# A change to a kernel

A Trainium2 kernel in raw Bass. Each change is traced through the code before it is run; then its result is given, and at the end why.

## The inputs

From the reference program:

~~~python
kernel_name = 'mk_gnn_preln_d2_gnn_r8_6061e9'
~~~

The reference program's inputs, by name, type and shape:

~~~text
x: float32 [6250, 128]
src: int32 [106250]
dst: int32 [106250]
edge_attr_16: float32 [106250, 16]
edge_attr_32: float32 [106250, 32]
L0_gnn_W_src: float32 [128, 128]
L0_gnn_b_src: float32 [128]
L0_gnn_W_dst: float32 [128, 128]
L0_gnn_b_dst: float32 [128]
L0_gnn_W_v: float32 [128, 128]
L0_gnn_b_v: float32 [128]
L1_gnn_W_node: float32 [128, 128]
L1_gnn_fc1: float32 [32, 128]
L1_gnn_b1: float32 [128]
L1_gnn_fc2: float32 [128, 128]
L1_gnn_b2: float32 [128]
L1_gnn_fc3: float32 [128, 128]
L1_gnn_b3: float32 [128]
L1_gnn_W_sh: float32 [16, 128]
L1_gnn_aW1: float32 [160, 128]
L1_gnn_ab1: float32 [128]
L1_gnn_aW2: float32 [128, 128]
L1_gnn_ab2: float32 [128]
L1_gnn_aW3: float32 [128, 8]
L1_gnn_ab3: float32 [8]
L1_gnn_W_out: float32 [128, 128]
~~~

## The kernel

This version passes the check below. Parts that the changes do not touch are left out, as marked.

~~~python
from contextlib import ExitStack
import concourse.bass as bass
from concourse import mybir
F32 = mybir.dt.float32
BF16 = mybir.dt.bfloat16
I32 = mybir.dt.int32
ALU = mybir.AluOpType
ACT = mybir.ActivationFunctionType
AX_X = mybir.AxisListType.X
RMAX = bass.bass_isa.ReduceOp.max
RADD = bass.bass_isa.ReduceOp.add
P = 128
N = 6250
E = 106250
C = 128
# ... lines 16 to 18 left out
IT = 512
TJ = IT // P
NI = (E + NB * (IT - 1)) // IT
OFF_MAX = -(-E // IT) * IT
EQ = -(-(OFF_MAX + IT) // P)
EP = EQ * P
SEL_DVE = 3
HEADS = 8
EA = 32
SH = 16
# ... lines 29 to 33 left out
U = 8
R = 4
LAPS = NI // U
assert NI % U == 0 and NBT % 2 == 0 and (OFF_MAX + IT) <= EP
def item(lap, u, d=0, turn=U):
    v = u + d
    return (lap + v // turn) * turn + v % turn, v % turn, lap + v // turn
def after(i, n):
    return not isinstance(i, int) or i >= n
def ring(s, lap):
    return s % R, lap * (U // R) + s // R
def exists(i, count):
    return not isinstance(i, int) or 0 <= i < count
def hold(eng, passed, *waits):
    for sem, n in waits:
# ... lines 49 to 51 left out
    for lap in (-1, 0):
# ... lines 53 to 57 left out
    for lap in (turns - 1, turns):
        for u in range(turn):
            step(lap, u)
def build(nc, x, src_pad, dst_pad, ea32, ea16, w0cat, b0cat, w1cat, fc1, b1, fc2, b2, fc3, b3, w_sh,
          aw1e, ab1, aw2, ab2, aw3, ab3, w_out, out):
    top = ExitStack()
    with top:
        def sb(name, shape, dt, stack=top):
            return stack.enter_context(nc.sbuf_tensor(name, shape, dt))
        def ps(name, shape, dt=F32, stack=top):
            return stack.enter_context(nc.psum_tensor(name, shape, dt))
        def sem(name, stack=top):
            return stack.enter_context(nc.semaphore(name))
        sp_passed = sem("sp_passed")
        pool_passed = sem("pool_passed")
        def dram(name, shape, dt):
            return nc.dram_tensor(name, shape, dt).ap()
        pen_d = dram("pen_d", [EP], BF16)
        low_d = dram("low_d", [EP], BF16)
        pair_d = dram("pair_d", [EP, 2], F32)
        items_d = dram("items_d", [NI, 4], I32)
# ... lines 79 to 84 stand in the diff
        iota_col = sb("iota_col", [P, 2], F32)
# ... lines 86 to 89 left out
        H = sb("H", [P, NBT, C], F32)
# ... lines 91 to 98 left out
            def link(ins):
                chain[1] += 1
                ins.then_inc(chain[0], 1)
                eng.wait_ge(chain[0], chain[1])
# ... lines 103 to 121 left out
        def index_pass():
            st = ExitStack()
            with st:
                before = sb("before", [P, EQ], I32, st)
# ... lines 126 to 153 left out
                with nc.Block() as block:
# ... lines 155 to 173 left out
                    def _(pool):
                        nc.gpsimd.memset(ident[:, :], 0.0).then_inc(s_const, 1)
                        pool.wait_ge(s_const, 1)
                        nc.gpsimd.affine_select(out=ident[:, :], in_=ident[:, :], compare_op=ALU.not_equal, fill=1.0,
                                                base=0, pattern=[[-1, P]], channel_multiplier=1).then_inc(s_const, 1)
                        nc.gpsimd.iota(iota_row[:, :], [[1, P]], base=0, channel_multiplier=0,
                                       allow_small_or_imprecise_dtypes=True).then_inc(s_const, 1)
                        nc.gpsimd.iota(iota_col[:, :], [[P, 2]], base=0, channel_multiplier=1,
                                       allow_small_or_imprecise_dtypes=True).then_inc(s_const, 1)
                        nc.gpsimd.memset(ones[:, :], 1.0).then_inc(s_const, 1)
                        nc.gpsimd.memset(table[:, :, :], 0).then_inc(s_const, 1)
                    @block.tensor
                    def _(pe):
                        pe.wait_ge(s_const, 6)
                        pe.wait_ge(s_count, NBT)
                        nc.tensor.matmul(total[:, :], ones[:, :], count[:, :], start=True, stop=True).then_inc(s_total, 1)
                    @block.vector
                    def _(dve):
                        chain = [0]
                        def link(ins):
                            chain[0] += 1
                            ins.then_inc(s_chain, 1)
                            dve.wait_ge(s_chain, chain[0])
# ... lines 197 to 225 left out
                        for g in range(2):
# ... lines 227 to 233 left out
                            link(nc.vector.tensor_reduce(off, gx, AX_X, ALU.add))
                            link(nc.vector.scalar_tensor_tensor(out=off, in0=me, scalar=float(IT), in1=off,
                                                                op0=ALU.mult, op1=ALU.add))
                            link(nc.vector.tensor_scalar(table[:, g, 0:1], off, float(OFF_MAX), None, ALU.min))
# ... lines 238 to 243 stand in the diff
                pre = f"n{layer}_"
# ... lines 245 to 250 left out
                rest = sb(pre + "rest", [P, 2, C], F32, st)
# ... lines 252 to 268 left out
                with nc.Block() as block:
# ... lines 270 to 308 left out
                    def _(pool):
                        pool.wait_ge(s_h, 1)
                        def step(lap, u):
                            i, s, _ = item(lap, u, 0, 2)
                            if not exists(i, NBT):
                                return
                            if after(i, 2):
                                pool.wait_ge(s_tp, i - 1)
                            nc.gpsimd.tensor_copy(h_b[:, s, :], H[:, bass.ds(i, 1), :].rearrange("p n c -> p (n c)")).then_inc(s_hb, 1)
                        run_items(pool, step, NBT // 2, 2)
                    @block.scalar
                    def _(act):
                        norm_scalar(act, stats, s_var, s_root)
                        def step(lap, u):
                            i, s, _ = item(lap, u, 0, 2)
                            if not exists(i, NBT):
                                return
                            act.wait_ge(s_tp, i + 1)
                            if after(i, 2):
                                act.wait_ge(s_pp, i - 1)
                            nc.scalar.activation(h_t[:, s, :], tp[s][:, :], ACT.Copy).then_inc(s_ht, 1)
                        run_items(act, step, NBT // 2, 2)
                    @block.vector
                    def _(dve):
# ... lines 333 to 359 left out
                        def step(lap, u):
# ... lines 361 to 375 left out
                            nc.vector.tensor_tensor(rest[:, s, :], part, hi, ALU.subtract).then_inc(s_step, 1)
                            dve.wait_ge(s_step, i * 3 + 2)
                            nc.vector.tensor_copy(mid, rest[:, s, :]).then_inc(s_step, 1)
                            dve.wait_ge(s_step, i * 3 + 3)
                            nc.vector.tensor_tensor(lo, rest[:, s, :], mid, ALU.subtract).then_inc(s_split, 1)
                        run_items(dve, step, NBT // 2, 2)
        def layer0_edges():
            st = ExitStack()
            with st:
                sidx = [sb(f"l0_sidx{k}", [P, TJ], I32, st) for k in range(U)]
                G = sb("l0_G", [P, R, TJ, 2 * C], F32, st)
                lo_t = sb("l0_lo", [P, R, IT], BF16, st)
                pen_t = sb("l0_pen", [P, R, IT], BF16, st)
                fd_t = sb("l0_fd", [P, R, 3 * C], BF16, st)
                pair_t = sb("l0_pair", [P, R, TJ, 2], F32, st)
                ends_t = sb("l0_ends", [P, R, TJ], F32, st)
                oht = sb("l0_oht", [P, R, IT], BF16, st)
                e_t = sb("l0_e", [P, R, IT + 1], F32, st)
                q_t = sb("l0_q", [P, 2, IT], F32, st)
                w_t = sb("l0_w", [P, 2, IT], F32, st)
# ... lines 396 to 399 left out
                sel = sb("l0_sel", [P, 2, TJ, P], F32, st)
# ... lines 401 to 405 left out
                ldi = [sem(f"l0_ldi{k}", st) for k in range(U)]
# ... lines 407 to 431 left out
                with nc.Block() as block:
                    @block.sync
                    def _(sp):
# ... lines 435 to 443 left out
                        def rows(lap, u, d):
# ... lines 445 to 458 left out
                            sp.dma_start(pair_t[:, g, :, :], pair_d[bass.ds(off, IT), :].rearrange("(p j) k -> p j k", j=TJ)).then_inc(ld[g], 16)
# ... lines 460 to 464 left out
                    def _(pool):
                        def select(lap, u, d):
                            i, s, _ = item(lap, u, d)
                            if not exists(i, NI):
                                return
                            hold(pool, pool_passed, (pairs_done, 2 * (i + 1)))
                            if after(i, 2):
                                hold(pool, pool_passed, (accp_ready, i - 1))
                            for j in range(SEL_DVE, TJ):
                                nc.gpsimd.tensor_scalar(sel[:, s % 2, j, :], iota_row[:, :], ends_t[:, s % R, j:j + 1], None,
                                                        ALU.is_equal).then_inc(sel_pool, 1)
                        def gather(lap, u, d):
                            i, s, lp = item(lap, u, d)
                            if not exists(i, NI):
                                return
                            g, _ = ring(s, lp)
                            if after(i, R):
                                hold(pool, pool_passed, (v_ready, i - R + 1))
                            hold(pool, pool_passed, (ldi[s], 16 * (lp + 1)))
                            for j in range(TJ):
                                nc.gpsimd.indirect_dma_start(
                                    out=G[:, g, j, :], out_offset=None, in_=rows_d[0][:, :],
# ... lines 487 to 493 stand in the diff
                        def front(lap, u, d):
                            i, s, lp = item(lap, u, d)
# ... lines 496 to 498 left out
                            g, gl = ring(s, lp)
                            pe.wait_ge(gat[g], 16 * TJ * (gl + 1))
                            pe.wait_ge(ld[g], 64 * (gl + 1))
                            pe.wait_ge(oht_ready, i + 1)
# ... lines 503 to 509 stand in the diff
                            for k in range(3):
# ... lines 511 to 516 stand in the diff
                                last = nc.tensor.matmul(vv[:, j, :], G[:, g, j, C:2 * C], ident[:, :], is_transpose=True,
                                                        start=(j == 0), stop=(j == TJ - 1), skip_group_check=True)
                            last.then_inc(v_ready, 1)
                        def turn(lap, u, d):
# ... lines 521 to 537 left out
                        def collect(lap, u, d):
# ... lines 539 to 542 left out
                            pe.wait_ge(sel_dve, i + 1)
                            pe.wait_ge(sel_pool, (TJ - SEL_DVE) * (i + 1))
# ... lines 545 to 547 left out
                            for j in range(TJ):
                                last = nc.tensor.matmul(accp[:, :], sel[:, b, j, :], sr_e[:, b, j, :],
                                                        start=(j == 0), stop=(j == TJ - 1))
# ... lines 551 to 558 stand in the diff
                        act.wait_ge(zeroed, 5)
                        def bring(lap, u, d):
# ... lines 561 to 566 left out
                            nc.scalar.activation(e_t[:, s % R, 1:IT + 1], A[s % 2][:, :], ACT.Copy).then_inc(a_copied, 1)
# ... lines 568 to 582 left out
                        def evacuate(lap, u, d):
# ... lines 584 to 589 left out
                            for k in range(2):
                                act.wait_ge(srt_ready, 2 * i + k + 1)
                                nc.scalar.activation(sr_e[:, b, 2 * k:2 * k + 2, :], sr_p[k][:, :, :],
# ... lines 593 to 600 stand in the diff
                        for t in (acc0, e_t[:, :, :], q_t[:, :, :], s_t[:, :, :], r_t[:, :, :]):
                            nc.vector.memset(t, 0.0).then_inc(zeroed, 1)
                        dve.wait_ge(zeroed, 5)
                        def onehot(lap, u, d):
                            i, s, lp = item(lap, u, d)
                            if not exists(i, NI):
                                return
                            g, gl = ring(s, lp)
                            dve.wait_ge(ld[g], 64 * (gl + 1))
                            if after(i, R):
                                dve.wait_ge(a_ready, i - R + 1)
                                dve.wait_ge(sel_pool, (TJ - SEL_DVE) * (i - R + 1))
                                dve.wait_ge(sel_dve, i - R + 1)
                            nc.vector.tensor_scalar(oht[:, g, :], lo_t[:, g, :], iota_col[:, 0:1], None,
                                                    ALU.is_equal).then_inc(oht_ready, 1)
                            mine = base_bc[:, bass.ds(i, 1)].to_broadcast([P, TJ])
                            nc.vector.tensor_tensor(local[:, bass.ds(i * TJ, TJ)], pair_t[:, g, :, 0], mine,
                                                    ALU.subtract).then_inc(pairs_done, 1)
                            nc.vector.tensor_tensor(ends_t[:, g, :], pair_t[:, g, :, 1], mine,
                                                    ALU.subtract).then_inc(pairs_done, 1)
                        def maximum(lap, u, d):
                            i, s, lp = item(lap, u, d)
                            if not exists(i, NI):
                                return
                            b = s % 2
                            g, gl = ring(s, lp)
# ... lines 627 to 643 left out
                        def sums(lap, u, d):
# ... lines 645 to 659 left out
                            nc.vector.tensor_tensor_scan(s_t[:, b, :], c_t[:, b, :], w_t[:, b, :],
                                                         s_t[:, 1 - b, IT - 1:IT], ALU.mult, ALU.add).then_inc(s_ready, 1)
                            dve.wait_ge(wv_ready, i + 1)
                            nc.vector.tensor_tensor_scan(r_t[:, b, :], c_t[:, b, :], wv_t[:, b, :],
                                                         r_t[:, 1 - b, IT - 1:IT], ALU.mult, ALU.add).then_inc(r_ready, 1)
                        def select(lap, u, d):
                            i, s, _ = item(lap, u, d)
                            if not exists(i, NI):
                                return
                            dve.wait_ge(pairs_done, 2 * (i + 1))
                            if after(i, 2):
                                dve.wait_ge(accp_ready, i - 1)
                            nc.vector.tensor_tensor(sel[:, s % 2, 0:SEL_DVE, :],
                                                    iota_row[:, :].unsqueeze(1).to_broadcast([P, SEL_DVE, P]),
                                                    ends_t[:, s % R, 0:SEL_DVE].unsqueeze(2).to_broadcast([P, SEL_DVE, P]),
                                                    ALU.is_equal).then_inc(sel_dve, 1)
                        def add(lap, u, d):
                            i, s, _ = item(lap, u, d)
                            if not exists(i, NI):
                                return
                            at = dve.value_load(items_row[0:1, bass.ds(i * 4 + 2, 1)], min_val=0, max_val=NB * 2 * C)
                            dve.wait_ge(accp_ready, i + 1)
                            if after(i, 1):
                                dve.wait_ge(acc_done, i)
                            mine = acc0[:, bass.ds(at, 2 * C)]
                            nc.vector.tensor_tensor(mine, mine, accp[:, :], ALU.add).then_inc(acc_done, 1)
                        def step(lap, u):
# ... lines 687 to 694 stand in the diff
            with st:
                sidx = [sb(f"l1_sidx{k}", [P, TJ], I32, st) for k in range(U)]
# ... lines 697 to 704 stand in the diff
                h2_t = sb("l1_h2", [P, 2, IT], F32, st)
# ... lines 706 to 723 stand in the diff
                A1 = ps("l1_A1", [P, IT], F32, st)
                H2 = ps("l1_H2", [P, IT], F32, st)
                A2 = ps("l1_A2", [P, IT], F32, st)
                SC = ps("l1_SC", [P, TJ, C], F32, st)
# ... lines 728 to 736 stand in the diff
                store = [sem(f"l1_store{k}", st) for k in range(R)]
                oht_ready = sem("l1_oht_ready", st)
                h1p = sem("l1_h1_product", st)
# ... lines 740 to 752 left out
                msg_ready = sem("l1_msg_ready", st)
# ... lines 754 to 770 stand in the diff
                                return
                            off = sp.value_load(items_row[0:1, bass.ds(i * 4, 1)], min_val=0, max_val=OFF_MAX)
                            g, gl = ring(s, lp)
                            if after(i, U):
                                hold(sp, sp_passed, (gat[g], 16 * TJ * (gl + 1 - U // R)))
                            sp.dma_start(sidx[s][:, :], src_pad[bass.ds(off, IT)].rearrange("(p j) -> p j", j=TJ)).then_inc(ldi[s], 16)
                        def rows(lap, u, d):
                            i, s, lp = item(lap, u, d)
# ... lines 779 to 781 left out
                            off = sp.value_load(items_row[0:1, bass.ds(i * 4, 1)], min_val=0, max_val=OFF_MAX)
                            row = sp.value_load(items_row[0:1, bass.ds(i * 4 + 1, 1)], min_val=0, max_val=NB * P)
                            if after(i, R):
                                hold(sp, sp_passed,
                                     (a1p, i - R + 1),
                                     (h1p, i - R + 1),
# ... lines 788 to 795 stand in the diff
                        run_items(sp, step)
                    @block.gpsimd
                    def _(pool):
                        def step(lap, u):
                            i, s, lp = item(lap, u, 4)
# ... lines 801 to 808 left out
                            for j in range(TJ):
                                nc.gpsimd.indirect_dma_start(
                                    out=G[:, g, j, :], out_offset=None, in_=rows_d[1][:, :],
                                    in_offset=bass.IndirectOffsetOnAxis(ap=sidx[s][:, j:j + 1], axis=0)).then_inc(gat[g], 16)
# ... lines 813 to 830 stand in the diff
                                pe.wait_ge(a1s, i)
                            av = A1[:, :].rearrange("p (e j) -> p j e", j=TJ)
                            for j in range(TJ):
                                nc.tensor.matmul(av[:, j, :], G[:, g, j, C:2 * C], ident[:, :], is_transpose=True,
                                                 start=(j == 0), stop=False, skip_group_check=True)
# ... lines 836 to 842 stand in the diff
                            if not exists(i, NI):
# ... lines 844 to 848 left out
                            nc.tensor.matmul(H2[:, :], w_fc2[:, :], h1_t[:, b, :], start=True, stop=True).then_inc(h2p, 1)
# ... lines 850 to 852 left out
                            nc.tensor.matmul(A2[:, :], w_aw2[:, :], a1_t[:, b, :], start=True, stop=True).then_inc(a2p, 1)
                        def third(lap, u, d):
# ... lines 855 to 861 left out
                            nc.tensor.matmul(SC[:, :, :], ones3[:, :], b3_3[:, :, :], start=True, stop=False,
                                             skip_group_check=True)
                            hv = h2_t[:, b, :].rearrange("p (e j) -> p j e", j=TJ)
                            sv = sh_t[:, s % R, :].rearrange("p (e j) -> p j e", j=TJ)
                            a2v = a2_t[:, b, :].rearrange("p (e j) -> p j e", j=TJ)
                            for j in range(TJ):
                                last = nc.tensor.matmul(SC[:, j, :], hv[:, j, :], w_fc3[:, :], start=False,
                                                        stop=(j == TJ - 1), skip_group_check=True)
                            last.then_inc(sc_ready, 1)
# ... lines 871 to 877 stand in the diff
                                pe.wait_ge(lg_done, i)
                            for j in range(TJ):
                                last = nc.tensor.matmul(LG[:, j, :], a2v[:, j, :], w_aw3[:, :], start=True, stop=True)
                            last.then_inc(lg_ready, 1)
# ... lines 882 to 884 left out
                            third(lap, u, 0)
# ... lines 886 to 892 stand in the diff
                                return
# ... lines 894 to 896 left out
                            nc.scalar.activation(out_t[:, s % 2, :], in_p[:, :], ACT.Silu,
                                                 bias=cols[:, col:col + 1]).then_inc(ready, 1)
# ... lines 899 to 908 left out
                        def keep(lap, u, d):
# ... lines 910 to 913 left out
                            act.dma_start(msg_d[bass.ds(i, 1), :, :].rearrange("a p c -> (a p) c"),
                                          msg_t[:, s % R, :]).then_inc(store[s % R], 16)
# ... lines 916 to 923 left out
                        for k in range(R):
# ... lines 925 to 946 stand in the diff
                                                    ALU.is_equal).then_inc(oht_ready, 1)
                        def message(lap, u, d):
                            i, s, lp = item(lap, u, d)
# ... lines 950 to 952 left out
                            g, gl = ring(s, lp)
                            dve.wait_ge(gat[g], 16 * TJ * (gl + 1))
# ... lines 955 to 998 left out
                    def _(sp):
                        def step(lap, u):
                            i, s, lp = item(lap, u)
                            if not exists(i, NI):
                                return
                            if after(i, R):
                                hold(sp, sp_passed, (accp_ready, i - R + 1))
                            sp.dma_start(msg_t[:, s % R, :, :], msg_d[bass.ds(i, 1), :, :].rearrange(
                                "a p (j c) -> (a p) j c", j=TJ)).then_inc(ld[s % R], 16)
                        run_items(sp, step)
                    @block.gpsimd
                    def _(pool):
                        pool.wait_ge(s_mx, 1)
                        nc.gpsimd.partition_all_reduce(mx_all[:, :], mx[:, :], P, RMAX).then_inc(s_mxa, 1)
                        pool.wait_ge(s_ex, HEADS)
                        nc.gpsimd.partition_all_reduce(tot_all[:, :], tot[:, :], P, RADD).then_inc(s_tot, 1)
                    @block.scalar
                    def _(act):
                        lg = logits.rearrange("p (t h) -> p h t", h=HEADS)
                        act.wait_ge(s_neg, 1)
                        for h in range(HEADS):
                            nc.scalar.activation(ex[:, h, :], lg[:, h, :], ACT.Exp, bias=neg[:, h:h + 1],
                                                 accum_out=tot[:, h:h + 1]).then_inc(s_ex, 1)
# ... lines 1022 to 1041 left out
                        def link(ins):
                            chain[0] += 1
                            ins.then_inc(s_chain, 1)
                            dve.wait_ge(s_chain, chain[0])
# ... lines 1046 to 1076 left out
                        def add(lap, u, d):
                            i, s, _ = item(lap, u, d)
                            if not exists(i, NI):
                                return
                            at = dve.value_load(items_row[0:1, bass.ds(i * 4 + 1, 1)], min_val=0, max_val=NB * P)
                            dve.wait_ge(accp_ready, i + 1)
                            if after(i, 1):
                                dve.wait_ge(acc_done, i)
                            mine = acc1[:, bass.ds(at, C)]
                            nc.vector.tensor_tensor(mine, mine, accp[s % 2][:, :], ALU.add).then_inc(acc_done, 1)
# ... lines 1087 to 1090 left out
        def finish():
            st = ExitStack()
            with st:
# ... lines 1094 to 1111 left out
                with nc.Block() as block:
                    @block.sync
                    def _(sp):
                        sp.dma_start(w_o[:, :], w_out).then_inc(s_in, 16)
                        sp.wait_ge(s_fin, 1)
                        full = N // P
                        sp.dma_start(out[0:full * P, :].rearrange("(n p) c -> p n c", p=P), O[:, 0:full, :]).then_inc(s_out, 16)
                        sp.dma_start(out[full * P:N, :], O[0:N - full * P, full, :]).then_inc(s_out, 16)
                        sp.wait_ge(s_out, 32)
# ... lines 1121 to 1138 left out
                    def _(pool):
                        def step(lap, u):
                            i, s, _ = item(lap, u, 0, 2)
                            if not exists(i, NBT):
                                return
                            if after(i, 2):
                                pool.wait_ge(s_tp, i - 1)
                            nc.gpsimd.tensor_copy(a_b[:, s, :], acc1[:, bass.ds(i * C, C)]).then_inc(s_ab, 1)
                        run_items(pool, step, NBT // 2, 2)
# ... lines 1148 to 1160 left out
                    def _(dve):
                        def step(lap, u):
# ... lines 1163 to 1166 left out
                            mine = H[:, bass.ds(i, 1), :].rearrange("p n c -> p (n c)")
                            nc.vector.tensor_tensor(mine, mine, pp[s][:, :], ALU.add).then_inc(s_sum, 1)
                        run_items(dve, step, NBT // 2, 2)
                        dve.wait_ge(s_sum, NBT)
# ... lines 1171 to 1176 stand in the diff
        layer1_edges()
        layer1_aggregate()
        finish()
def kernel(x, src, dst, edge_attr_16, edge_attr_32, L0_gnn_W_src, L0_gnn_b_src, L0_gnn_W_dst, L0_gnn_b_dst,
# ... lines 1181 to 1192 left out
    half = C // 2
# ... lines 1194 to 1211 left out
    for name, a in laid.items():
        a = np.ascontiguousarray(a)
        arrays[f"in_{name}_dram"] = a
        args.append(nc.dram_tensor(f"in_{name}_dram", a.shape, mybir.dt.from_np(a.dtype), kind="ExternalInput").ap())
    args.append(nc.dram_tensor("out_dram", (N, C), F32, kind="ExternalOutput").ap())
# ... lines 1217 to 1219 left out
~~~

## The check

Each version is built for the chip and then run in the instruction-level simulator with its race detector on. The run must end, and the outputs must be finite and agree with the reference within bounds. A version can fail by a data race, a semaphore race, a deadlock, NaN or inf, wrong values, a read of memory that it has not written, or a refusal by the build. The simulator fills memory that was never written with NaN and refuses most reads of bytes that still belong to an earlier tile. The race detector takes semaphore waits and drains, with what follows from them, as order. Queue order serves between TensorE's matmuls and transposes, except in the row-tile case below; on another engine it does not order a compute instruction's write after an earlier compute instruction's read, whatever the distance. It also counts as data races, when nothing orders them, two engines on one PSUM bank and 32-partition quadrant, reads included; two matmuls from different row tiles of one tiling mode into one bank and quadrant; and two Pool instructions in which different Q7 cores both read or both write the same 16 partitions, the cores being counted from each operand's start partition. A wait on an engine's compute instruction covers its earlier compute instructions. Most reads of SBUF or PSUM bytes last written under another tensor's name are refused, padding included.

## Change 1, to the kernel above

~~~diff
--- before.py
+++ after.py
@@ -79,6 +79,8 @@
         base_d = dram("base_d", [NI], F32)
         rows_d = [dram(f"rows{l}_d", [NP, 2 * C], F32) for l in range(2)]
         dst_d = [dram(f"dst{l}_d", [NP, 3 * C], BF16) for l in range(2)]
+        ea_d = dram("ea_d", [3 * EA, EP], BF16)
+        sh_d = dram("sh_d", [3 * SH, EP], BF16)
         msg_d = dram("msg_d", [NI, P, TJ * C], F32)
         ident = sb("ident", [P, P], F32)
         iota_row = sb("iota_row", [P, P], F32)
@@ -238,6 +240,74 @@
                             link(nc.vector.tensor_scalar(table[:, g, 1:2], nb, float(P), None, ALU.mult))
                             link(nc.vector.tensor_scalar(table[:, g, 2:3], nb, float(2 * C), None, ALU.mult))
                             nc.vector.tensor_scalar(base[:, g:g + 1], nb, float(P), None, ALU.mult).then_inc(s_table, 1)
+        def split_attributes():
+            cols = EP // (P // SH) // 8
+            chunks = []
+            for a, d, k in ((ea32, ea_d, EA), (ea16, sh_d, SH)):
+                q = P // k
+                av = a.rearrange("c (q k) -> (c q) k", q=q)
+                dv = [d[m * k:(m + 1) * k, :].rearrange("c (q k) -> (c q) k", q=q) for m in range(3)]
+                for o in range(0, EP // q, cols):
+                    chunks.append((av[:, o:o + cols], [v[:, o:o + cols] for v in dv]))
+            slots = 3
+            st = ExitStack()
+            with st:
+                whole = sb("sa_x", [P, slots, cols], F32, st)
+                part = sb("sa_part", [P, slots, 3, cols], BF16, st)
+                s_load = [sem(f"sa_load{k}", st) for k in range(slots)]
+                s_store = [sem(f"sa_store{k}", st) for k in range(slots)]
+                s_one = sem("sa_one", st)
+                s_rest = sem("sa_rest", st)
+                s_two = sem("sa_two", st)
+                s_three = sem("sa_three", st)
+                with nc.Block() as block:
+                    @block.sync
+                    def _(sp):
+                        def load(n):
+                            if n >= slots:
+                                sp.wait_ge(s_three, n - slots + 1)
+                            sp.dma_start(whole[:, n % slots, :], chunks[n][0]).then_inc(s_load[n % slots], 16)
+                        def store(n):
+                            sp.wait_ge(s_two, n + 1)
+                            sp.wait_ge(s_three, n + 1)
+                            for m in range(3):
+                                sp.dma_start(chunks[n][1][m], part[:, n % slots, m, :]).then_inc(s_store[n % slots], 16)
+                        for n in range(slots - 1):
+                            load(n)
+                        for n in range(len(chunks)):
+                            if n + slots - 1 < len(chunks):
+                                load(n + slots - 1)
+                            store(n)
+                        for k in range(slots):
+                            sp.wait_ge(s_store[k], 48 * (len(chunks) // slots))
+                    @block.scalar
+                    def _(act):
+                        def one(n):
+                            k = n % slots
+                            act.wait_ge(s_load[k], 16 * (n // slots + 1))
+                            if n >= slots:
+                                act.wait_ge(s_store[k], 48 * (n // slots))
+                            nc.scalar.activation(part[:, k, 0, :], whole[:, k, :], ACT.Copy).then_inc(s_one, 1)
+                        one(0)
+                        for n in range(len(chunks)):
+                            if n + 1 < len(chunks):
+                                one(n + 1)
+                            act.wait_ge(s_rest, n + 1)
+                            nc.scalar.activation(part[:, n % slots, 1, :], whole[:, n % slots, :], ACT.Copy).then_inc(s_two, 1)
+                    @block.vector
+                    def _(dve):
+                        def rest(n):
+                            x_ = whole[:, n % slots, :]
+                            dve.wait_ge(s_one, n + 1)
+                            nc.vector.tensor_tensor(x_, x_, part[:, n % slots, 0, :], ALU.subtract).then_inc(s_rest, 1)
+                        rest(0)
+                        for n in range(len(chunks)):
+                            if n + 1 < len(chunks):
+                                rest(n + 1)
+                            k = n % slots
+                            dve.wait_ge(s_two, n + 1)
+                            nc.vector.tensor_tensor(part[:, k, 2, :], whole[:, k, :], part[:, k, 1, :],
+                                                    ALU.subtract).then_inc(s_three, 1)
         def node_tables(layer, w_dram, bias_dram):
             st = ExitStack()
             with st:
@@ -487,7 +557,7 @@
                                     in_offset=bass.IndirectOffsetOnAxis(ap=sidx[s][:, j:j + 1], axis=0)).then_inc(gat[g], 16)
                         def step(lap, u):
                             gather(lap, u, 4)
-                            select(lap, u, 0)
+                            select(lap, u, -1)
                         run_items(pool, step)
                     @block.tensor
                     def _(pe):
@@ -503,7 +573,6 @@
                             if after(i, 2):
                                 pe.wait_ge(a_copied, i - 1)
                             av = A[b][:, :].rearrange("p (e j) -> p j e", j=TJ)
-                            vv = V[b][:, :].rearrange("p (e j) -> p j e", j=TJ)
                             for j in range(TJ):
                                 nc.tensor.matmul(av[:, j, :], G[:, g, j, 0:C], ident[:, :], is_transpose=True,
                                                  start=(j == 0), stop=False, skip_group_check=True)
@@ -511,6 +580,13 @@
                                 last = nc.tensor.matmul(A[b][:, :], fd_t[:, g, k * C:(k + 1) * C], oht[:, g, :],
                                                         start=False, stop=(k == 2), skip_group_check=True)
                             last.then_inc(a_ready, 1)
+                        def values(lap, u, d):
+                            i, s, lp = item(lap, u, d)
+                            if not exists(i, NI):
+                                return
+                            g, gl = ring(s, lp)
+                            vv = V[s % 2][:, :].rearrange("p (e j) -> p j e", j=TJ)
+                            pe.wait_ge(gat[g], 16 * TJ * (gl + 1))
                             if after(i, 2):
                                 pe.wait_ge(wv_ready, i - 1)
                             for j in range(TJ):
@@ -551,8 +627,9 @@
                             last.then_inc(accp_ready, 1)
                         def step(lap, u):
                             front(lap, u, 2)
-                            collect(lap, u, -1)
-                            turn(lap, u, 0)
+                            turn(lap, u, -1)
+                            collect(lap, u, -2)
+                            values(lap, u, 1)
                         run_items(pe, step)
                     @block.scalar
                     def _(act):
@@ -593,8 +670,8 @@
                                                      ACT.Copy).then_inc(sre_ready, 1)
                         def step(lap, u):
                             bring(lap, u, 2)
+                            evacuate(lap, u, -1)
                             exps(lap, u, 1)
-                            evacuate(lap, u, -1)
                         run_items(act, step)
                     @block.vector
                     def _(dve):
@@ -687,8 +764,8 @@
                             onehot(lap, u, 3)
                             maximum(lap, u, 1)
                             sums(lap, u, 0)
-                            select(lap, u, 0)
-                            add(lap, u, -2)
+                            select(lap, u, -1)
+                            add(lap, u, -3)
                         run_items(dve, step)
         def layer1_edges():
             st = ExitStack()
@@ -697,8 +774,8 @@
                 G = sb("l1_G", [P, R, TJ, 2 * C], F32, st)
                 lo_t = sb("l1_lo", [P, R, IT], BF16, st)
                 pd_t = sb("l1_pd", [P, R, 3 * C], BF16, st)
-                ea_t = sb("l1_ea", [EA, R, IT], F32, st)
-                sh_t = sb("l1_sh", [SH, R, IT], F32, st)
+                ea_t = sb("l1_ea", [4 * EA, R, IT], BF16, st)
+                sh_t = sb("l1_sh", [4 * SH, R, IT], BF16, st)
                 oht = sb("l1_oht", [P, R, IT], BF16, st)
                 h1_t = sb("l1_h1", [P, 2, IT], F32, st)
                 a1_t = sb("l1_a1", [P, 2, IT], F32, st)
@@ -706,18 +783,18 @@
                 a2_t = sb("l1_a2", [P, 2, IT], F32, st)
                 pre_t = sb("l1_pre", [P, 2, TJ, C], F32, st)
                 msg_t = sb("l1_msg", [P, R, TJ * C], F32, st)
-                w_fc1 = sb("l1_fc1", [EA, C], F32, st)
-                w_aw1 = sb("l1_aw1", [EA, C], F32, st)
+                w_fc1 = sb("l1_fc1", [4 * EA, 2, C], BF16, st)
+                w_aw1 = sb("l1_aw1", [4 * EA, 2, C], BF16, st)
+                w_sh_t = sb("l1_wsh", [4 * SH, 2, C], BF16, st)
+                small = [sb(f"l1_small{k}", [EA, C], F32, st) for k in range(4)]
+                small_cut = [sb(f"l1_small_cut{k}", [EA, 3, C], BF16, st) for k in range(4)]
+                small_rest = sb("l1_small_rest", [EA, C], F32, st)
                 w_fc2 = sb("l1_fc2", [P, C], F32, st)
                 w_aw2 = sb("l1_aw2", [P, C], F32, st)
                 w_fc3 = sb("l1_fc3", [P, C], F32, st)
-                w_sh_t = sb("l1_wsh", [SH, C], F32, st)
                 w_aw3 = sb("l1_aw3", [P, HEADS], F32, st)
                 cols = sb("l1_cols", [P, 4], F32, st)
                 ab3_bc = sb("l1_ab3", [P, HEADS], F32, st)
-                b3_row = sb("l1_b3row", [1, C], F32, st)
-                b3_rest = sb("l1_b3rest", [1, C], F32, st)
-                b3_cut = sb("l1_b3cut", [1, 3, C], BF16, st)
                 b3_3 = sb("l1_b3", [3, TJ, C], BF16, st)
                 ones3 = sb("l1_ones3", [3, P], BF16, st)
                 H1 = ps("l1_H1", [P, IT], F32, st)
@@ -728,9 +805,10 @@
                 SP_ = ps("l1_SHP", [P, TJ, C], F32, st)
                 LG = ps("l1_LG", [P, TJ, HEADS], F32, st)
                 s_w = sem("l1_weights", st)
-                s_b3 = sem("l1_b3_loaded", st)
-                s_cut = sem("l1_b3_cut", st)
-                s_b3m = sem("l1_b3_moved", st)
+                s_small = sem("l1_small_loaded", st)
+                s_cut = sem("l1_small_cut", st)
+                s_placed = sem("l1_small_placed", st)
+                CUTS, PLACED = 4 * 4 + 4, 3 * 6 + 3 * TJ
                 ldi = [sem(f"l1_ldi{k}", st) for k in range(U)]
                 ld = [sem(f"l1_ld{k}", st) for k in range(R)]
                 gat = [sem(f"l1_gat{k}", st) for k in range(R)]
@@ -754,17 +832,24 @@
                 with nc.Block() as block:
                     @block.sync
                     def _(sp):
-                        for t, w in ((w_fc1, fc1), (w_aw1, aw1e), (w_fc2, fc2), (w_aw2, aw2), (w_fc3, fc3),
-                                     (w_sh_t, w_sh), (w_aw3, aw3)):
+                        for t, w in ((small[0][:, :], fc1), (small[1][:, :], aw1e), (small[2][0:SH, :], w_sh),
+                                     (small[3][0:1, :], b3.rearrange("(k c) -> k c", k=1))):
+                            sp.dma_start(t, w).then_inc(s_small, 16)
+                        for t, w in ((w_fc2, fc2), (w_aw2, aw2), (w_fc3, fc3), (w_aw3, aw3)):
                             sp.dma_start(t[:, :], w).then_inc(s_w, 16)
                         for k, v in enumerate((b1, ab1, b2, ab2)):
                             sp.dma_start(cols[:, k:k + 1], v.rearrange("(p k) -> p k", k=1)).then_inc(s_w, 16)
                         sp.dma_start(ab3_bc[:, :], ab3.partition_broadcast(P)).then_inc(s_w, 16)
-                        sp.dma_start(b3_row[:, :], b3.rearrange("(k c) -> k c", k=1)).then_inc(s_b3, 16)
-                        sp.wait_ge(s_cut, 5)
+                        sp.wait_ge(s_cut, CUTS)
+                        for k, (t, n) in enumerate(((w_fc1, EA), (w_aw1, EA), (w_sh_t, SH))):
+                            for half, parts in enumerate(((0, 0, 0), (1, 1, None, 2))):
+                                for group, m in enumerate(parts):
+                                    if m is not None:
+                                        sp.dma_start(t[group * n:(group + 1) * n, half, :],
+                                                     small_cut[k][0:n, m, :]).then_inc(s_placed, 16)
                         for k in range(3):
                             for j in range(TJ):
-                                sp.dma_start(b3_3[k:k + 1, j, :], b3_cut[0:1, k, :]).then_inc(s_b3m, 16)
+                                sp.dma_start(b3_3[k:k + 1, j, :], small_cut[3][0:1, k, :]).then_inc(s_placed, 16)
                         def indices(lap, u, d):
                             i, s, lp = item(lap, u, d)
                             if not exists(i, NI):
@@ -788,8 +873,9 @@
                                      (sh_ready, i - R + 1))
                             sp.dma_start(lo_t[:, g, :], low_d[bass.ds(off, IT)].partition_broadcast(P)).then_inc(ld[g], 16)
                             sp.dma_start(pd_t[:, g, :], dst_d[1][bass.ds(row, P), :]).then_inc(ld[g], 16)
-                            sp.dma_start(ea_t[:, g, :], ea32[:, bass.ds(off, IT)]).then_inc(ld[g], 16)
-                            sp.dma_start(sh_t[:, g, :], ea16[:, bass.ds(off, IT)]).then_inc(ld[g], 16)
+                            for t, d, n in ((ea_t, ea_d, EA), (sh_t, sh_d, SH)):
+                                sp.dma_start(t[0:3 * n, g, :], d[:, bass.ds(off, IT)]).then_inc(ld[g], 16)
+                                sp.dma_start(t[3 * n:4 * n, g, :], d[0:n, bass.ds(off, IT)]).then_inc(ld[g], 16)
                         def step(lap, u):
                             indices(lap, u, 4)
                             rows(lap, u, 0)
@@ -813,18 +899,19 @@
                         run_items(pool, step)
                     @block.tensor
                     def _(pe):
-                        pe.wait_ge(s_w, 16 * 12)
-                        pe.wait_ge(s_cut, 5)
-                        pe.wait_ge(s_b3m, 16 * 3 * TJ)
+                        pe.wait_ge(s_w, 16 * 9)
+                        pe.wait_ge(s_cut, CUTS)
+                        pe.wait_ge(s_placed, 16 * PLACED)
                         def first(lap, u, d):
                             i, s, lp = item(lap, u, d)
                             if not exists(i, NI):
                                 return
                             g, gl = ring(s, lp)
-                            pe.wait_ge(ld[g], 64 * (gl + 1))
+                            pe.wait_ge(ld[g], 96 * (gl + 1))
                             if after(i, 1):
                                 pe.wait_ge(h1s, i)
-                            nc.tensor.matmul(H1[:, :], w_fc1[:, :], ea_t[:, g, :], start=True, stop=True).then_inc(h1p, 1)
+                            nc.tensor.matmul(H1[:, :], w_fc1[0:3 * EA, 0, :], ea_t[0:3 * EA, g, :], start=True, stop=False)
+                            nc.tensor.matmul(H1[:, :], w_fc1[:, 1, :], ea_t[:, g, :], start=False, stop=True).then_inc(h1p, 1)
                             pe.wait_ge(gat[g], 16 * TJ * (gl + 1))
                             pe.wait_ge(oht_ready, i + 1)
                             if after(i, 1):
@@ -836,7 +923,9 @@
                             for k in range(3):
                                 nc.tensor.matmul(A1[:, :], pd_t[:, g, k * C:(k + 1) * C], oht[:, g, :],
                                                  start=False, stop=False, skip_group_check=True)
-                            nc.tensor.matmul(A1[:, :], w_aw1[:, :], ea_t[:, g, :], start=False, stop=True,
+                            nc.tensor.matmul(A1[:, :], w_aw1[0:3 * EA, 0, :], ea_t[0:3 * EA, g, :], start=False, stop=False,
+                                             skip_group_check=True)
+                            nc.tensor.matmul(A1[:, :], w_aw1[:, 1, :], ea_t[:, g, :], start=False, stop=True,
                                              skip_group_check=True).then_inc(a1p, 1)
                         def second(lap, u, d):
                             i, s, _ = item(lap, u, d)
@@ -871,7 +960,8 @@
                             if after(i, 1):
                                 pe.wait_ge(pre_ready, i)
                             for j in range(TJ):
-                                last = nc.tensor.matmul(SP_[:, j, :], sv[:, j, :], w_sh_t[:, :], start=True, stop=True)
+                                nc.tensor.matmul(SP_[:, j, :], sv[0:3 * SH, j, :], w_sh_t[0:3 * SH, 0, :], start=True, stop=False)
+                                last = nc.tensor.matmul(SP_[:, j, :], sv[:, j, :], w_sh_t[:, 1, :], start=False, stop=True)
                             last.then_inc(sh_ready, 1)
                             pe.wait_ge(a2s, i + 1)
                             if after(i, 1):
@@ -886,7 +976,7 @@
                         run_items(pe, step)
                     @block.scalar
                     def _(act):
-                        act.wait_ge(s_w, 16 * 12)
+                        act.wait_ge(s_w, 16 * 9)
                         def silu(lap, u, d, product, ready, used, out_t, in_p, col):
                             i, s, _ = item(lap, u, d)
                             if not exists(i, NI):
@@ -925,22 +1015,29 @@
                             act.wait_ge(store[k], 16 * (NI // R))
                     @block.vector
                     def _(dve):
-                        dve.wait_ge(s_b3, 16)
-                        nc.vector.tensor_copy(b3_cut[0:1, 0, :], b3_row[:, :]).then_inc(s_cut, 1)
-                        dve.wait_ge(s_cut, 1)
-                        nc.vector.tensor_tensor(b3_rest[:, :], b3_row[:, :], b3_cut[0:1, 0, :], ALU.subtract).then_inc(s_cut, 1)
-                        dve.wait_ge(s_cut, 2)
-                        nc.vector.tensor_copy(b3_cut[0:1, 1, :], b3_rest[:, :]).then_inc(s_cut, 1)
-                        dve.wait_ge(s_cut, 3)
-                        nc.vector.tensor_tensor(b3_cut[0:1, 2, :], b3_rest[:, :], b3_cut[0:1, 1, :], ALU.subtract).then_inc(s_cut, 1)
-                        nc.vector.memset(ones3[:, :], 1.0).then_inc(s_cut, 1)
-                        dve.wait_ge(s_w, 16 * 12)
+                        done = 0
+                        def link(ins):
+                            nonlocal done
+                            done += 1
+                            ins.then_inc(s_cut, 1)
+                            dve.wait_ge(s_cut, done)
+                        link(nc.vector.memset(ones3[:, :], 1.0))
+                        for t in (w_fc1, w_aw1, w_sh_t):
+                            link(nc.vector.memset(t[:, :, :], 0.0))
+                        dve.wait_ge(s_small, 64)
+                        for k, n in enumerate((EA, EA, SH, 1)):
+                            v, cut, rest = small[k][0:n, :], small_cut[k], small_rest[0:n, :]
+                            link(nc.vector.tensor_copy(cut[0:n, 0, :], v))
+                            link(nc.vector.tensor_tensor(rest, v, cut[0:n, 0, :], ALU.subtract))
+                            link(nc.vector.tensor_copy(cut[0:n, 1, :], rest))
+                            link(nc.vector.tensor_tensor(cut[0:n, 2, :], rest, cut[0:n, 1, :], ALU.subtract))
+                        dve.wait_ge(s_w, 16 * 9)
                         def onehot(lap, u, d):
                             i, s, lp = item(lap, u, d)
                             if not exists(i, NI):
                                 return
                             g, gl = ring(s, lp)
-                            dve.wait_ge(ld[g], 64 * (gl + 1))
+                            dve.wait_ge(ld[g], 96 * (gl + 1))
                             if after(i, R):
                                 dve.wait_ge(a1p, i - R + 1)
                             nc.vector.tensor_scalar(oht[:, g, :], lo_t[:, g, :], iota_col[:, 0:1], None,
@@ -1171,6 +1268,7 @@
                         norm_vector(dve, [s_chain, 0], H[:, :, :], s_var, s_root, stats, O[:, :, :], False)
                         nc.vector.tensor_tensor(O[:, :, :], O[:, :, :], X[:, :, :], ALU.add).then_inc(s_fin, 1)
         index_pass()
+        split_attributes()
         node_tables(0, w0cat, b0cat)
         layer0_edges()
         node_tables(1, w1cat, None)
~~~

### Trace

1. The diff, hunk by hunk.
- `ea_d` [96, EP] and `sh_d` [48, EP] bf16 DRAM tensors are added.
- `split_attributes` is added: `whole`, `part`, 10 semaphores, and SP, ACT and DVE streams.
- Layer 0 Pool: `select` goes from offset 0 to -1.
- Layer 0 PE: the V transposes leave `front` and become `values`. The step becomes front 2, turn -1, collect -2, values 1.
- Layer 0 ACT: `evacuate` moves in front of `exps`.
- Layer 0 DVE: `select` goes from 0 to -1 and `add` from -2 to -3.
- Layer 1: `ea_t`, `sh_t` and the three small weights become bf16 with stacked parts. `s_small`, `s_cut` and `s_placed` guard their making, `ld` counts 96 per turn, and the products are done in two matmuls.
- The call `split_attributes()` follows `index_pass()`.

2. Sizes of the new pass. OFF_MAX = 208*512 = 106496 and EP = 836*128 = 107008. `cols` = 107008//8//8 = 1672. For EA, q = 4 and 26752/1672 = 16 chunks; for SH, q = 8 and 13376/1672 = 8 chunks. There are 24 chunks, 8 per slot, so the last wait 48*8 = 384 is exact. Source and destination both put row c, piece q on partition c*q_count + q, 128 in all.
Space: 3*1672*4 = 20064 bytes plus 3*3*1672*2 = 30096 gives 50160 per partition. Layer 0's printed buffers alone exceed that: G 16384, lo and pen 8192, fd 3072, oht 4096, e 8208, q and w 8192, sel 4096, over 52000, on top of the same outer stack. No new peak arises here.

3. Order in the new pass. Can `load(3)` overwrite `whole` slot 0 too early? It waits `s_three` >= 1; the third DVE write waited on `s_two`, and ACT's second copy waited on `s_rest`, so every reader of slot 0 lies behind it. `part` slot 0 is rewritten by `one(3)` after `s_store[0]` >= 48, the full count of three DMAs. `third(0)` reads what `rest(0)` wrote on the same engine; the VectorE page of the Trainium skill says its drain alone does not make that safe, but the chain `s_rest`, ACT, `s_two` >= 1 does.
Trips: ACT issues one(0), one(1), two(0); DVE issues rest(0), rest(1), third(0); SP issues loads 0, 1, 2, then store(0), load(3), store(1). `one(3)` needs load(3) and store(0), both issued before store(2). The pass ends.

4. Layer 0 offsets. Let t be the step's base item, lap*8+u. DVE at step t runs, in the printed order, `onehot` for t+3, `maximum` for t+1, `sums` for t, `select` for t-1 and `add` for t-3. The old order had `select` for t. `onehot` is unchanged by the diff, and so are its waits.

5. Does `onehot` still find the `sel_dve` it waits on? Its lines are `if after(i, R):`, then `dve.wait_ge(sel_dve, i - R + 1)`. With R = 4 and i = t+3 the bound is t: the selects of items 0 to t-1 must have completed. The printed increment is in DVE's own `select`, `ALU.is_equal).then_inc(sel_dve, 1)`, one per item; `collect` agrees with `pe.wait_ge(sel_dve, i + 1)`.
By hand from the first trips:
- lap -1, u = 5 (t = -3): onehot(0), no ring wait.
- t = -2, -1, 0: onehot(1), (2), (3), none with i >= 4. `select` is called for -3, -2 and -1, all rejected by `exists`. At the end of t = 0, `sel_dve` is 0.
- lap 0, u = 1 (t = 1): onehot(4) comes first in the step. `after(4, 4)` holds, and the wait is `sel_dve` >= 1. The select of item 0 is called in this same step, after `onehot`, `maximum` and `sums`.
DVE therefore waits for an instruction that stands behind the wait in its own stream. Before the change, `select` for item 0 was called at t = 0, ahead of onehot(4), and the bound was met.

6. Could another engine satisfy it? Pool's `select` increments `sel_pool`, a different semaphore, and the wait on it (>= 1) can be met: Pool needs `pairs_done` >= 2, given by onehot(0). Before that, `a_ready` >= 1 needs only front(0), fed by gather, loads and `oht_ready`. Nothing printed outside DVE's `select` touches `sel_dve`. The middle trip has the same form: at t = 100 the wait is for 100, while only selects 0 to 98 were issued. The block is structural and does not depend on timing.

7. The other layer 0 moves. `values(i)` waits `gat[g]` and `wv_ready` >= i-1 before rewriting V[i%2], and `v_ready` still follows front(i)'s reads of G, since PE issues front(i) one step earlier. The bodies of `turn`, `exps` and `maximum` are left out, so their depth at the new offsets cannot be closed; nothing in them stands ahead of onehot(4) in a way that would issue DVE's `select` sooner.

8. Layer 1, briefly. CUTS = 4 memsets + 16 = 20, matching the `link` count. PLACED = 3*6 + 12 = 30, matching three pieces in half 0, three in half 1 and twelve b3 rows. `s_w` counts 4+4+1 = 9. `ld` has lo, pd, two ea and two sh loads, 6*16 = 96. The w tiles are zeroed before the placing DMAs by `s_cut` >= 20, so group 2 of half 1 is zero, not unwritten. The matmuls contract 96, 128, 48 and 64 bf16 partitions from partition 0, with equal spans on both operands. In `SP_`, each j's start clears the bank's bits but not its data, as the PSUM page of the Trainium skill states; the matmul after it adds only to columns just written. No build refusal appears here.

9. Weighing. The split pass and layer 1 bookkeeping close on their counts. The layer 0 shift moves DVE's `select` one step later without moving `onehot`, whose ring of four for `ends_t` allows exactly the old distance. At item 4 DVE waits on its own later instruction on every schedule, in the first layer's edge pass. The forecast is a hang there.

Verdict before the run: it deadlocks (chance of passing: 3 in 100).

### Result

The version deadlocked.

~~~text
DeadlockException: Deadlock detected!
simulate(): machine quiescent with 10 timeline(s) still parked — deadlock:
  Core 0: DVE waits for an instruction of its own.
  The program has branches, so an instruction said to be still to come may never run.
  Core 0: DVE is stuck at I-4403 (TensorScalarPtr, kernel.py:691): l0_sel_dve (Sem172) is 0 and must be >= 1. DVE I-4428 (TensorTensor, kernel.py:749) would add 1, but comes 14 instructions after this wait, on the same engine; 23 more instructions would add to it.
  Core 0: PE is stuck at I-2987 (EventSemaphore, just before kernel.py:577): l0_oht_ready (Sem153) is 4 and must be >= 5. DVE I-4403 (TensorScalarPtr, kernel.py:691) would add 1, but DVE is stuck at it; 19 more instructions would add to it.
  Core 0: SP is stuck at I-1361 (EventSemaphore, just before kernel.py:526): l0_gap_ready (Sem161) is 2 and must be >= 3. DVE I-4417 (TensorTensor, kernel.py:720) would add 1, but comes 8 instructions after I-4403, where DVE is stuck; 21 more instructions would add to it.
  Core 0: PL is stuck at I-2468 (EventSemaphore, just before kernel.py:555): l0_v_ready (Sem156) is 3 and must be >= 4. PE I-3018 (Matmult, kernel.py:593) would add 1, b
~~~

## Trying a fix

Step 5 found it: `l0_sel_dve`, 0 and needed at 1, is the wait of `onehot(4)` at I-4403, ahead of DVE's own I-4428. The repair must issue `select(i - R)` before `onehot(i)`; offset 2 for `onehot` does so and keeps the moved `select`.

~~~diff
--- before.py
+++ after.py
@@ -762,5 +762,5 @@
                             nc.vector.tensor_tensor(mine, mine, accp[:, :], ALU.add).then_inc(acc_done, 1)
                         def step(lap, u):
-                            onehot(lap, u, 3)
+                            onehot(lap, u, 2)
                             maximum(lap, u, 1)
                             sums(lap, u, 0)
~~~

At step t `onehot(t+2)` needs selects up to t-2, and DVE issued that one at t-1; Pool's `sel_pool` bound drops alike. `front(t+2)` now meets its one-hot in the same step, while `maximum(t+1)` needs only the previous step. No count or space changes. The left-out bodies of `turn`, `collect` and `sums` may hide another wait, and layer 1 has not run yet; the odds are still good. Chance of passing: 82 in 100.

The patched version passed the check.

The run bears out the cause, and layer 1 too passes; the patched version was not run on a chip. The patch cures the fault with its waits unchanged and gives up one item of `onehot`'s lead over `front`. "The repair must issue `select(i - R)` before `onehot(i)`" holds only while `ends_t` keeps R slots and the bound stands. That `maximum(t+1)` "needs only the previous step" rests on left-out lines. No hunk was tested alone.

## Why change 1 failed

Where one engine both waits for the release of a ring slot and alone makes that release, the wait can be met only if the releasing call stands ahead of it in that engine's stream. The code's bound `i - R + 1` gives the distance. Before the change, `select` at offset 0 met it one step ahead of `onehot`, with no slack to spare. A chip would hang too: the PSUM page of the Trainium skill says VectorE's queue is strict FIFO, so the later increment cannot overtake the wait.

The trace in hindsight. The verdict was right. Step 5 decided it, and step 6 ruled out another engine. The middle trip in step 6 also holds: at t = 100 the item is 103 and the bound is 103 - 4 + 1 = 100, so selects 0 to 99 are needed, and only 0 to 98 had been called. Step 7 left `turn`, `exps` and `maximum` open because their bodies are left out; of the three only `turn` has a new offset, since `exps` and `maximum` both stay at 1, so the words "at the new offsets" in step 7 do not fit those two. The passing run of the patched version shows that none of the three blocks this check.

To carry over. When a software-pipelined call is moved to a later step, or a wait on it to an earlier one, recompute every wait on its semaphore: the producer call must be issued before the wait whenever both stand in one engine's stream.
